# Moving the residual copy and the x2 addition into the output from the heads phase to the time-mix phase, without the x2 scratch tensor

A Trainium2 kernel in raw Bass, reviewed for correctness before it was run.

## The reference

~~~python
import numpy as np
import jax
import jax.numpy as jnp
def _softmax(x, axis=-1):
    return jax.nn.softmax(x, axis=axis)
def _gelu(x):
    return jax.nn.gelu(x, approximate=True)
def _silu(x):
    return jax.nn.silu(x)
def _sigmoid(x):
    return jax.nn.sigmoid(x)
def _layernorm(x, axis=-1, eps=1e-05):
    m = jnp.mean(x, axis=axis, keepdims=True)
    v = jnp.var(x, axis=axis, keepdims=True)
    return (x - m) / jnp.sqrt(v + eps)
def _scatter_add(tgt, idx, src, axis=0):
    return tgt.at[idx].add(src)
def _segment_sum(src, seg, n):
    return jax.ops.segment_sum(src, seg, n)
kernel_name = 'mk_prb_d1_jaxref_r4_c1c510'
def setup_inputs(seed: int=0):
    np.random.seed(seed)
    _w = jnp.asarray
    def _L0_attn_setup():
        import jax, jax.numpy as jnp
        import numpy as np
        EPS = 1e-12
        def _ln(x, g, b):
            m = x.mean(-1, keepdims=True)
            v = x.var(-1, keepdims=True)
            return (x - m) / jnp.sqrt(v + EPS) * g + b
        def _shift(x):
            return jnp.pad(x[:, :-1], ((0, 0), (1, 0), (0, 0)))
        key = jax.random.key(seed)
        ks = jax.random.split(key, 20)
        B, T, H = (4, 512, 512)
        I = 4 * H
        f32 = jnp.float32
        def gamma(k):
            return 1.0 + 0.1 * jax.random.normal(k, (H,), f32)
        def beta(k):
            return 0.1 * jax.random.normal(k, (H,), f32)
        def w(k, i, o):
            return 0.02 * jax.random.normal(k, (i, o), f32)
        return {'x': jax.random.normal(ks[0], (B, T, H), f32), 'ln1_g': gamma(ks[1]), 'ln1_b': beta(ks[2]), 'ln2_g': gamma(ks[3]), 'ln2_b': beta(ks[4]), 'tm_g': gamma(ks[5]), 'tm_b': beta(ks[6]), 'time_decay': -(0.2 + jax.random.uniform(ks[7], (H,), f32)), 'time_first': jax.random.uniform(ks[8], (H,), f32), 'Wk': w(ks[9], H, H), 'Wv': w(ks[10], H, H), 'Wr': w(ks[11], H, H), 'Wo': w(ks[12], H, H), 'bo': jnp.zeros((H,), f32), 'cm_g': gamma(ks[13]), 'cm_b': beta(ks[14]), 'Wck': w(ks[15], H, I), 'Wcv': w(ks[16], I, H), 'Wcr': w(ks[17], H, H)}
    _L0_attn_in = _L0_attn_setup()
    def _L0_ffn_setup():
        import jax, jax.numpy as jnp
        import numpy as np
        B, S, HID = (2, 512, 512)
        NUM_HEADS = 16
        HEAD_DIM = HID // NUM_HEADS
        NUM_EXPERTS = 8
        TOP_K = 2
        INTER = 1024
        EPS = 1e-05
        def _rmsnorm(x, w, eps=EPS):
            return x * jax.lax.rsqrt(jnp.mean(x * x, axis=-1, keepdims=True) + eps) * w
        def _moe(x_flat, Wr, Wg, Wu, Wd):
            T = x_flat.shape[0]
            logits = x_flat @ Wr.T
            top_logits, top_idx = jax.lax.top_k(logits, TOP_K)
            probs = jax.nn.softmax(top_logits, axis=-1)
            cw = jnp.zeros((T, NUM_EXPERTS), x_flat.dtype)
            cw = cw.at[jnp.arange(T)[:, None], top_idx].add(probs)
            hg = jnp.einsum('eih,th->eti', Wg, x_flat)
            hu = jnp.einsum('eih,th->eti', Wu, x_flat)
            y = jnp.einsum('ehi,eti->eth', Wd, jax.nn.silu(hg) * hu)
            return jnp.einsum('eth,te->th', y, cw)
        key = jax.random.key(seed)
        ks = jax.random.split(key, 12)
        sd_h = 1.0 / np.sqrt(HID)
        sd_i = 1.0 / np.sqrt(INTER)
        return {'x': jax.random.normal(ks[0], (B, S, HID), jnp.float32), 'Wq': jax.random.normal(ks[1], (HID, HID), jnp.float32) * sd_h, 'Wk': jax.random.normal(ks[2], (HID, HID), jnp.float32) * sd_h, 'Wv': jax.random.normal(ks[3], (HID, HID), jnp.float32) * sd_h, 'Wo': jax.random.normal(ks[4], (HID, HID), jnp.float32) * sd_h, 'w_ln1': jnp.ones((HID,), jnp.float32), 'w_ln2': jnp.ones((HID,), jnp.float32), 'Wr': jax.random.normal(ks[5], (NUM_EXPERTS, HID), jnp.float32) * sd_h, 'Wg': jax.random.normal(ks[6], (NUM_EXPERTS, INTER, HID), jnp.float32) * sd_h, 'Wu': jax.random.normal(ks[7], (NUM_EXPERTS, INTER, HID), jnp.float32) * sd_h, 'Wd': jax.random.normal(ks[8], (NUM_EXPERTS, HID, INTER), jnp.float32) * sd_i}
    _L0_ffn_in = _L0_ffn_setup()
    _d = {'L0_attn_x': _L0_attn_in['x'], 'L0_attn_ln1_g': _L0_attn_in['ln1_g'], 'L0_attn_ln1_b': _L0_attn_in['ln1_b'], 'L0_attn_ln2_g': _L0_attn_in['ln2_g'], 'L0_attn_ln2_b': _L0_attn_in['ln2_b'], 'L0_attn_tm_g': _L0_attn_in['tm_g'], 'L0_attn_tm_b': _L0_attn_in['tm_b'], 'L0_attn_time_decay': _L0_attn_in['time_decay'], 'L0_attn_time_first': _L0_attn_in['time_first'], 'L0_attn_Wk': _L0_attn_in['Wk'], 'L0_attn_Wv': _L0_attn_in['Wv'], 'L0_attn_Wr': _L0_attn_in['Wr'], 'L0_attn_Wo': _L0_attn_in['Wo'], 'L0_attn_bo': _L0_attn_in['bo'], 'L0_attn_cm_g': _L0_attn_in['cm_g'], 'L0_attn_cm_b': _L0_attn_in['cm_b'], 'L0_attn_Wck': _L0_attn_in['Wck'], 'L0_attn_Wcv': _L0_attn_in['Wcv'], 'L0_attn_Wcr': _L0_attn_in['Wcr'], 'L0_ffn_Wq': _L0_ffn_in['Wq'], 'L0_ffn_Wk': _L0_ffn_in['Wk'], 'L0_ffn_Wv': _L0_ffn_in['Wv'], 'L0_ffn_Wo': _L0_ffn_in['Wo'], 'L0_ffn_w_ln1': _L0_ffn_in['w_ln1'], 'L0_ffn_w_ln2': _L0_ffn_in['w_ln2'], 'L0_ffn_Wr': _L0_ffn_in['Wr'], 'L0_ffn_Wg': _L0_ffn_in['Wg'], 'L0_ffn_Wu': _L0_ffn_in['Wu'], 'L0_ffn_Wd': _L0_ffn_in['Wd']}
    _x0 = _d['L0_attn_x']
    _d['L0_attn_x'] = jax.random.normal(jax.random.fold_in(jax.random.key(seed), 1), (4, 512, 512), dtype=_x0.dtype)
    del _x0
    return _d
def reference(L0_attn_x, L0_attn_ln1_g, L0_attn_ln1_b, L0_attn_ln2_g, L0_attn_ln2_b, L0_attn_tm_g, L0_attn_tm_b, L0_attn_time_decay, L0_attn_time_first, L0_attn_Wk, L0_attn_Wv, L0_attn_Wr, L0_attn_Wo, L0_attn_bo, L0_attn_cm_g, L0_attn_cm_b, L0_attn_Wck, L0_attn_Wcv, L0_attn_Wcr, L0_ffn_Wq, L0_ffn_Wk, L0_ffn_Wv, L0_ffn_Wo, L0_ffn_w_ln1, L0_ffn_w_ln2, L0_ffn_Wr, L0_ffn_Wg, L0_ffn_Wu, L0_ffn_Wd):
    def _L0_attn_ref(x, ln1_g, ln1_b, ln2_g, ln2_b, tm_g, tm_b, time_decay, time_first, Wk, Wv, Wr, Wo, bo, cm_g, cm_b, Wck, Wcv, Wcr):
        import jax, jax.numpy as jnp
        import numpy as np
        EPS = 1e-12
        def _ln(x, g, b):
            m = x.mean(-1, keepdims=True)
            v = x.var(-1, keepdims=True)
            return (x - m) / jnp.sqrt(v + EPS) * g + b
        def _shift(x):
            return jnp.pad(x[:, :-1], ((0, 0), (1, 0), (0, 0)))
        B, T, H = x.shape
        x1 = _ln(x, ln1_g, ln1_b)
        xln = _ln(x1, tm_g, tm_b)
        xs = _shift(xln)
        mix = xln * time_first + xs * (1.0 - time_first)
        v = xln @ Wv
        r = jax.nn.sigmoid(mix @ Wr)
        dec = jnp.exp(time_decay[None, :] * (T - 1 - jnp.arange(T))[:, None])
        vmix = jnp.einsum('bth,th->bh', v, dec)[:, None, :]
        time_out = r * (vmix @ Wo + bo)
        x2 = x + time_out
        xc = _ln(_ln(x2, ln2_g, ln2_b), cm_g, cm_b)
        xcs = _shift(xc)
        kc = jnp.square(jax.nn.relu(xcs @ Wck))
        vc = kc @ Wcv
        rc = jax.nn.sigmoid(xc @ Wcr)
        return x2 + rc * vc
    def _L0_ffn_ref(x, Wq, Wk, Wv, Wo, w_ln1, w_ln2, Wr, Wg, Wu, Wd):
        import jax, jax.numpy as jnp
        import numpy as np
        B, S, HID = (2, 512, 512)
        NUM_HEADS = 16
        HEAD_DIM = HID // NUM_HEADS
        NUM_EXPERTS = 8
        TOP_K = 2
        INTER = 1024
        EPS = 1e-05
        def _rmsnorm(x, w, eps=EPS):
            return x * jax.lax.rsqrt(jnp.mean(x * x, axis=-1, keepdims=True) + eps) * w
        def _moe(x_flat, Wr, Wg, Wu, Wd):
            T = x_flat.shape[0]
            logits = x_flat @ Wr.T
            top_logits, top_idx = jax.lax.top_k(logits, TOP_K)
            probs = jax.nn.softmax(top_logits, axis=-1)
            cw = jnp.zeros((T, NUM_EXPERTS), x_flat.dtype)
            cw = cw.at[jnp.arange(T)[:, None], top_idx].add(probs)
            hg = jnp.einsum('eih,th->eti', Wg, x_flat)
            hu = jnp.einsum('eih,th->eti', Wu, x_flat)
            y = jnp.einsum('ehi,eti->eth', Wd, jax.nn.silu(hg) * hu)
            return jnp.einsum('eth,te->th', y, cw)
        b, s, hid = x.shape
        residual = x
        xn = _rmsnorm(x, w_ln1)
        q = (xn @ Wq.T).reshape(b, s, NUM_HEADS, HEAD_DIM)
        k = (xn @ Wk.T).reshape(b, s, NUM_HEADS, HEAD_DIM)
        v = (xn @ Wv.T).reshape(b, s, NUM_HEADS, HEAD_DIM)
        scale = 1.0 / np.sqrt(HEAD_DIM)
        attn = jnp.einsum('bqhd,bkhd->bhqk', q, k) * scale
        causal = jnp.tril(jnp.ones((s, s), bool))
        attn = jnp.where(causal[None, None], attn, -jnp.inf)
        attn = jax.nn.softmax(attn, axis=-1)
        h = jnp.einsum('bhqk,bkhd->bqhd', attn, v).reshape(b, s, hid)
        x = residual + h @ Wo.T
        residual = x
        xn = _rmsnorm(x, w_ln2)
        moe_out = _moe(xn.reshape(-1, hid), Wr, Wg, Wu, Wd).reshape(b, s, hid)
        return residual + moe_out
    x = L0_attn_x
    xn = _layernorm(x, axis=-1)
    x = x + _L0_attn_ref(xn, L0_attn_ln1_g, L0_attn_ln1_b, L0_attn_ln2_g, L0_attn_ln2_b, L0_attn_tm_g, L0_attn_tm_b, L0_attn_time_decay, L0_attn_time_first, L0_attn_Wk, L0_attn_Wv, L0_attn_Wr, L0_attn_Wo, L0_attn_bo, L0_attn_cm_g, L0_attn_cm_b, L0_attn_Wck, L0_attn_Wcv, L0_attn_Wcr) + _L0_ffn_ref(xn, L0_ffn_Wq, L0_ffn_Wk, L0_ffn_Wv, L0_ffn_Wo, L0_ffn_w_ln1, L0_ffn_w_ln2, L0_ffn_Wr, L0_ffn_Wg, L0_ffn_Wu, L0_ffn_Wd)
    return x
_drawn_inputs = setup_inputs
def setup_inputs(seed=0):
    import zlib
    import numpy as np
    out = dict(_drawn_inputs(seed))
    spreads = {'L0_attn_bo': (0.0, 0.494), 'L0_ffn_w_ln1': (1.0, 0.6), 'L0_ffn_w_ln2': (1.0, 0.6)}
    factors = {'L0_attn_ln1_g': 8.0,
     'L0_attn_ln1_b': 6.775,
     'L0_attn_ln2_g': 8.0,
     'L0_attn_ln2_b': 8.0,
     'L0_attn_tm_g': 8.0,
     'L0_attn_tm_b': 5.715,
     'L0_attn_time_decay': 4.97,
     'L0_attn_time_first': 8.0,
     'L0_attn_Wr': 6.826,
     'L0_attn_cm_g': 8.0,
     'L0_attn_cm_b': 8.0,
     'L0_attn_Wcr': 6.846}
    for name, (base, spread) in spreads.items():
        noise = np.random.default_rng([zlib.crc32(name.encode()), seed]).standard_normal(out[name].shape)
        drawn = base * np.exp(spread * noise) if base else spread * noise
        out[name] = jnp.asarray(drawn.astype(out[name].dtype))
    for name, factor in factors.items():
        out[name] = (out[name] * factor).astype(out[name].dtype)
    return out
~~~

## The kernel before

This version passed the check below.

Parts that the change does not touch are left out, as marked.

~~~python
from contextlib import ExitStack
import concourse.bass as bass
from concourse import mybir
F32 = mybir.dt.float32
F32R = mybir.dt.float32r
BF16 = mybir.dt.bfloat16
ALU = mybir.AluOpType
ACT = mybir.ActivationFunctionType
AX = mybir.AxisListType
P = 128
B, S, H = 4, 512, 512
TT = S // P
HC = H // P
HEADS, HD = 16, 32
E = 8
I_CM = 2048
I_MOE = 1024
CH = 256
CK = CH // P
CHUNKS_E = I_MOE // CH
T_ALL = B * TT
TILE = 256
TP = TILE // P
UNITS = (2 * B * S - E) // P + E
WIDES = 16
NARROWS = UNITS - TP * WIDES
TILES = WIDES + NARROWS
TURN_SUBS = 2 * TP + 1
MAX_UNITS = B * S // P
ROUTE = 2 * TT * E + 2 * TT
TOKENS = B * S
SUBS = (NARROWS + 1) * TURN_SUBS
I32 = mybir.dt.int32
NEG = -1.0e30
LN_EPS = 1e-5
LN12_EPS = 1e-12
RMS_EPS = 1e-5
QK_SCALE = HD ** -0.5
# ... lines 39 to 44 left out
def time_mix_phase(nc, psum, ident, d):
    MOMENTS, AFFINE = 2 * TT + 2, 2 * TT
    FIRST = MOMENTS + 1
    STATS_A = FIRST + AFFINE + MOMENTS
    STATS_C = 2 * MOMENTS + AFFINE
    signals = []
    with ExitStack() as ctx:
        def sb(name, shape, dt=F32):
            return ctx.enter_context(nc.sbuf_tensor("tm_" + name, shape, dt))
        def sem(name):
            signals.append(nc.alloc_semaphore(name="tm_" + name))
            return signals[-1]
        with ExitStack() as shared:
            w_stage = shared.enter_context(nc.sbuf_tensor("tm_w_stage", [P, 3, HC * H], F32))
# ... lines 59 to 73 left out
        x_in = sb("x_in", [P, TT, H])
        xn = sb("xn", [P, TT, H])
        t1 = sb("t1", [P, TT, H])
        xT = sb("xT", [P, HC, S + 2])
# ... lines 78 to 81 left out
        m_lo = sb("m_lo", [P, HC, S], F32R)
        x2 = sb("x2", [P, TT, H])
        xc_hi = sb("xc_hi", [P, HC, S], F32R)
        xc_lo = sb("xc_lo", [P, HC, S], F32R)
        vmix = sb("vmix", [P, HC])
        A, A_TWICE, C = range(3)
# ... lines 88 to 112 left out
        v_done = sem("v_done")
        vmix_step = sem("vmix_step")
        r_done = sem("r_done")
        r_ready = sem("r_ready")
        res_loaded = sem("res_loaded")
        x2_step = sem("x2_step")
        xc_hi_ready = sem("xc_hi_ready")
        xc_lo_ready = sem("xc_lo_ready")
        rc_done = sem("rc_done")
        rc_ready = sem("rc_ready")
        xn_out = sem("xn_out")
        x2_out = sem("x2_out")
        xc_out = sem("xc_out")
        rc_out = sem("rc_out")
        N_CONST = 6
        CONSTS = HC + 4
        R = TT + 1
        tokens = "(j p) h -> p j h"
        block = ctx.enter_context(nc.Block())
        @block.sync
        def _(sp):
            def load_x(b):
                sp.dma_start(x_in[:, :, :], d["x"][b].rearrange(tokens, p=P)).then_inc(x_loaded, 16)
            def xn_rows_out(b):
                sp.wait_ge(xn_ready, b * TT + TT)
                sp.dma_start(d["xn"][b].rearrange(tokens, p=P), xn[:, :, :]).then_inc(xn_out, 16)
            def xc_halves_out(b):
                sp.wait_ge(xc_hi_ready, b * HC + HC)
                sp.dma_start(d["xc_hi"][b], xc_hi[:, :, :].bitcast(F32)).then_inc(xc_out, 16)
                sp.wait_ge(xc_lo_ready, b * HC + HC)
                sp.dma_start(d["xc_lo"][b], xc_lo[:, :, :].bitcast(F32)).then_inc(xc_out, 16)
            def sequence(b, before, more, more2):
                sp.wait_ge(xn_out, b * 16 + 16)
                sp.dma_start(xn_res[:, :, :], d["xn"][b].rearrange(tokens, p=P)).then_inc(res_loaded, 16)
                if more:
                    xn_rows_out(b + 1)
                if more2:
                    sp.wait_ge(stat[A], (b + 1) * STATS_A + FIRST + TT)
                    load_x(b + 2)
                sp.wait_ge(x2_step, b * 2 * TT + 2 * TT)
                sp.dma_start(d["x2"][b].rearrange(tokens, p=P), x2[:, :, :]).then_inc(x2_out, 16)
                if before:
                    xc_halves_out(b - 1)
            load_x(0)
            sp.dma_start(vecs[:, :, :], d["vecs"]).then_inc(const_in, 16)
            for n in range(4):
                sp.dma_start(rows[:, n, :], d["rows"][n:n + 1, :].partition_broadcast(P)).then_inc(const_in, 16)
            sp.dma_start(bo_row[:, :], d["rows"][4:5, :]).then_inc(const_in, 16)
            for n in range(3):
                sp.dma_start(w_stage[:, n, :], d["w_tm"][n]).then_inc(w_in, 16)
            sp.dma_start(wo[:, :, :], d["w_tm"][3].rearrange("p (k n) -> p k n", k=HC)).then_inc(res_loaded, 16)
            xn_rows_out(0)
            sp.wait_ge(stat[A], FIRST + TT)
            load_x(1)
            sp.wait_ge(res_loaded, 16)
            sp.wait_ge(consts_ready, CONSTS)
            sp.wait_ge(w_lo_ready, 3)
            sequence(0, False, True, True)
            with sp.Fori(1, B - 2) as b:
                sequence(b, True, True, True)
            sequence(B - 2, True, True, False)
            sequence(B - 1, True, False, False)
            xc_halves_out(B - 1)
            sp.wait_ge(w_in, 16 * 3)
            sp.wait_ge(xn_out, 16 * B)
            sp.wait_ge(x2_out, 16 * B)
            sp.wait_ge(xc_out, 32 * (B + 1))
            sp.wait_ge(rc_out, 16 * (B + TT))
        @block.gpsimd
        def _(pool):
            pool.iota(steps_left[:, :], [[-1, S]], base=S - 1, channel_multiplier=0,
                      allow_small_or_imprecise_dtypes=True).then_inc(steps_ready, 1)
            pool.memset(minus_half[:, :, :], -0.5).then_inc(steps_ready, 1)
            pool.wait_ge(steps_ready, 2)
            def inverse_root(chain, at):
                pool.wait_ge(stat[chain], at + 2 * TT + 1)
                pool.tensor_tensor(rstd[:, chain, :], var_eps[:, chain, :], minus_half[:, 0, :],
                                   ALU.pow).then_inc(rstd_ready[chain], 1)
            def inverse_roots_x(b):
                pool.wait_ge(stat[A], b * STATS_A + 2 * TT + 2)
                pool.tensor_tensor(rstd[:, A:C, :], var_eps[:, A:C, :], minus_half[:, :, :],
                                   ALU.pow).then_inc(rstd_ready[A], 1)
            def low(dst, src, hi, hi_ready, first, step, ready):
                for c in range(HC):
                    pool.wait_ge(hi_ready, first + step * (c + 1))
                    pool.tensor_tensor(dst[:, c, :], src(c), hi[:, c, :].bitcast(F32), ALU.subtract).then_inc(ready, 1)
            def low_x(b):
                low(x_lo, lambda c: xT[:, c, 1:S + 1], x_hi, x_split, b * 3 * HC, 3, x_lo_ready)
            def low_mix(b):
                low(m_lo, lambda c: mix[:, c, :], m_hi, m_hi_ready, b * HC, 1, m_lo_ready)
            def low_xc(b, xcT):
                low(xc_lo, lambda c: xcT[:, c, :], xc_hi, xc_hi_ready, b * HC, 1, xc_lo_ready)
            def sequence(b, before, more):
                if before:
                    inverse_root(C, (b - 1) * STATS_C)
                if more:
                    inverse_roots_x(b + 1)
                if before:
                    inverse_root(C, (b - 1) * STATS_C + MOMENTS + AFFINE)
                if more:
                    inverse_root(A, (b + 1) * STATS_A + FIRST + AFFINE)
                if before:
                    low_xc(b - 1, xcT)
                if more:
                    low_x(b + 1)
                    low_mix(b + 1)
            inverse_roots_x(0)
            inverse_root(A, FIRST + AFFINE)
            low_x(0)
            low_mix(0)
            sequence(0, False, True)
            with pool.Fori(1, B - 1) as b:
                sequence(b, True, True)
            sequence(B - 1, True, False)
            inverse_root(C, (B - 1) * STATS_C)
            inverse_root(C, (B - 1) * STATS_C + MOMENTS + AFFINE)
            low_xc(B - 1, mix)
        @block.scalar
        def _(act):
            def normed(dst, src, chain, end, ready):
                act.wait_ge(stat[chain], end)
                for j in range(TT):
                    act.activation(dst[:, j, :], src[:, j, :], ACT.Identity, bias=nmr[:, chain, j:j + 1],
                                   scale=rstd[:, chain, j:j + 1]).then_inc(ready, 1)
            def norm_x(b):
                normed(xn, x_in, A, b * STATS_A + FIRST, xn_ready)
            def norm_x1(b):
                normed(t1, t1, A, (b + 1) * STATS_A, norm_ready[A])
            def norm_x2(b):
                normed(t2, t2, C, (b + 1) * STATS_C, norm_ready[C])
# ... lines 243 to 263 left out
            def gate_r(b, before):
                if before:
                    act.wait_ge(x2_out, b * 16)
                for j in range(TT):
                    act.wait_ge(r_done, b * R + j + 1)
                    act.activation(x2[:, j, :], psum[HC + j][:, :], ACT.Sigmoid).then_inc(r_ready, 1)
            def gate_rc(b, rc, last=False):
                for j in range(TT):
                    act.wait_ge(rc_done, b * TT + j + 1)
                    act.activation(rc[:, j, :], psum[HC + j][:, :], ACT.Sigmoid).then_inc(rc_ready, 1)
                    if last:
                        act.wait_ge(rc_ready, b * TT + TT + j + 1)
                        act.dma_start(d["rc"][b][j * P:(j + 1) * P, :], rc[:, j, :]).then_inc(rc_out, 16)
                if not last:
                    act.wait_ge(rc_ready, b * TT + 2 * TT)
                    act.dma_start(d["rc"][b].rearrange(tokens, p=P), rc[:, :, :]).then_inc(rc_out, 16)
            def sequence(b, before, more):
                if more:
# ... lines 282 to 315 left out
        def _(dve):
# ... lines 317 to 354 left out
            def first_moments_x2(b):
                moments(C, x2, b * STATS_C, LN12_EPS)
            def norm_x2(b):
                at = b * STATS_C
                scales(C, at + MOMENTS, b * 2)
                affine_norm(C, t2, x2, R_G2, R_B2, at + MOMENTS, C)
                moments(C, t2, at + MOMENTS + AFFINE, LN12_EPS)
            def mixed(b):
# ... lines 363 to 378 left out
            def residual(b):
                dve.wait_ge(r_done, b * R + R)
                for j in range(TT):
                    dve.wait_ge(r_ready, b * TT + j + 1)
                    dve.tensor_tensor(x2[:, j, :], x2[:, j, :], psum[0][:, :], ALU.mult).then_inc(x2_step, 1)
                dve.wait_ge(res_loaded, b * 16 + 32)
                for j in range(TT):
                    dve.wait_ge(x2_step, b * 2 * TT + j + 1)
                    dve.tensor_tensor(x2[:, j, :], x2[:, j, :], xn_res[:, j, :], ALU.add).then_inc(x2_step, 1)
                dve.wait_ge(x2_step, b * 2 * TT + 2 * TT)
            def sequence(b, before, more, more2):
                if more:
# ... lines 391 to 437 left out
        def _(pe):
# ... lines 439 to 470 left out
            def time_row(b):
# ... lines 472 to 474 left out
                pe.matmul(psum[0][:, :], lhsT=ones_row[:, :], rhs=bo_row[:, :], start=False,
                          stop=True).then_inc(r_done, 1)
            def rc(b):
                pe.wait_ge(xc_lo_ready, b * HC + HC)
                by_token(2, xc_hi, xc_lo, rc_done)
            def sequence(b, before, more):
# ... lines 481 to 488 left out
                if more:
                    pe.wait_ge(x2_step, b * 2 * TT + TT)
                    turn_x(b + 1)
                if before:
# ... lines 493 to 509 left out
class Router:
    MEMBER, SLOTS, DONE = 1, 38 + E, 50 + E
    MASKS, CONSTS = 5, 10
    def __init__(self, nc, ctx, routing):
        def sb(nm, shape, dt=F32):
            return ctx.enter_context(nc.sbuf_tensor("rt_" + nm, shape, dt))
# ... lines 516 to 563 left out
    def use(self, ctx, rank_bank, total_bank, raw):
        def sem(nm):
            return ctx.enter_context(self.nc.semaphore("rt_" + nm))
# ... lines 567 to 715 left out
def heads_phase(nc, psum, ident, causal, routing, first_tile, route, d):
    N = B * HEADS
    LAG = 5
    SLOTS = 8
    SET = 4
    PAIRS = HEADS // 2
    PAIR = 2 * HD
    V_SLOTS = 3
    O_SLOTS = 6
    RAW = 6
    STACK = 3 * HD
    DEEP = 4
    CHUNKS = I_CM // (DEEP * P)
    STEPS = N + LAG + 2
    FIRST_PROJ = HEADS + LAG + 1
    V_HI_COLS, V_HI_STEP, V_HI_TILE = 7 * HD, 4 * HD, 3 * HD
    V_LO_COLS, V_LO_STEP, V_LO_TILE = 3 * HD, 2 * HD, HD
    S_PARTS = (((3, 0),), ((2, 0), (0, 3 * P)), ((1, 0),))
    T_PARTS = (((0, 0),), ((3, 0), (1, P)), ((2, 0),))
    T_COLS = (512, 512, 256)
    T_AT = {0: 0, 3: S, 1: S + P, 2: 2 * S}
    PT_COLS = sum(T_COLS)
# ... lines 738 to 750 left out
    def step_of(k):
# ... lines 752 to 754 left out
        return STEPS
    order, fresh, slices = [], [], []
    def lay_out():
        placed = 0
        for m in range(DEEP):
            slices.append(("up", 0, 0, m))
        for n in range(B * CHUNKS):
            b, c = divmod(n, CHUNKS)
            downs = [("down", b, c, m) for m in range(DEEP)]
            block = []
            for m in range(DEEP):
                block.append(("up", b, c, m))
                here = len(order) + len(block)
                if m < DEEP - 1 and placed < B and step_of(here) >= HEADS * placed + FIRST_PROJ:
                    cut = m + 1
                    for i in range(cut):
                        mine = [("proj", placed, 0, q) for q in range(DEEP) if q * cut // DEEP == i]
                        fresh.append([len(slices) + q for q in range(len(mine))])
                        slices.extend(mine)
                    for i in range(DEEP):
                        block.append(("proj", placed, 0, i))
                        fresh.append([])
                    rest = DEEP - cut
# ... lines 778 to 786 left out
            for m in range(DEEP):
                block.append(downs[m])
                if n + 1 < B * CHUNKS:
                    fresh.append([len(slices)])
                    slices.append(("up", *divmod(n + 1, CHUNKS), m))
                else:
                    fresh.append([])
            order.extend(block)
        assert placed == B and len(fresh) == len(order) == B * 2 * DEEP * CHUNKS + B * TT
    lay_out()
    PIECES = len(order)
    ups_before = [sum(o[0] == "up" for o in order[:k]) for k in range(PIECES + 1)]
    sums_before = [k - ups_before[k] for k in range(PIECES + 1)]
    adds_before = [B + sum(o[0] == "proj" or o[0] == "down" and o[2] == CHUNKS - 1 for o in order[:k])
                   for k in range(PIECES + 1)]
    slice_at = {w: n for n, w in enumerate(slices)}
    proj_at = [order.index(("proj", b, 0, 0)) for b in range(B)]
    assert proj_at[B - 1] == pieces_before(STEPS)
    square_at, scale_at, turn_at, logits_at = {}, {}, {}, {}
    choose_at, odds_at, weigh_at = {}, {}, {}
    for b in range(B):
        k0 = proj_at[b]
        slow = 2 if b < B - 1 else 1
        for j in range(TT):
            square_at[k0 + 1 + j] = b, j
            scale_at[k0 + 2 + slow * j] = b, j
# ... lines 813 to 819 left out
    TAIL = proj_at[B - 1]
# ... lines 821 to 824 left out
    with ExitStack() as ctx:
        def sb(name, shape, dt=F32):
            return ctx.enter_context(nc.sbuf_tensor("hd_" + name, shape, dt))
        def sem(name):
            return ctx.enter_context(nc.semaphore("hd_" + name))
# ... lines 830 to 834 left out
        with ExitStack() as same:
            p_full, o, relu, a = (same.enter_context(nc.sbuf_tensor("hd_" + n, shape, F32)) for n, shape in (
# ... lines 837 to 912 left out
        xn_in = sem("xn_in")
        sq_ready = sem("sq_ready")
        mean_ready = sem("mean_ready")
        rstd_ready = sem("rstd_ready")
        norm_ready = sem("norm_ready")
        rows_out = [sem(f"rows_out{n}") for n in range(2)]
        rows_turned = sem("rows_turned")
        xT_ready = sem("xT_ready")
        logits_done = sem("logits_done")
        logits_taken = sem("logits_taken")
        routed = sem("routed")
        odds_ready = sem("odds_ready")
        x_out = sem("x_out")
        added = sem("added")
        table_filled = sem("table_filled")
        table_in = sem("table_in")
        sent = sem("sent")
        first_in = sem("first_in")
        first_rows = sem("first_rows")
        CONSTS = 6
        S_BANK, T_BANK = psum[0:2], psum[2:4]
        o_bank, misc_bank = psum[4], psum[7]
        def up_bank(k):
            return psum[4] if k >= TAIL and ups_before[k] % 2 else psum[5]
        def sum_bank(k):
            return psum[0] if k >= TAIL and sums_before[k] % 2 else psum[6]
        tokens = "(j p) h -> p j h"
        x_cols = slice(2, S + 2)
        def pieces(s):
# ... lines 942 to 944 left out
        def _(sp):
            def load_slice(w):
                kind, b, c, m = slices[w]
                src = {"up": d["w_up"][c * DEEP + m], "down": d["w_dn"][c * DEEP + m],
                       "proj": d["w_o"][m]}[kind]
                sp.dma_start(raw[:, w % RAW, :], src).then_inc(raw_in[w % RAW], 16)
            def load_slot(g):
# ... lines 952 to 960 left out
            def load_xn(b):
                sp.dma_start(xp[:, :, :], d["xn"][b].rearrange(tokens, p=P)).then_inc(xn_in, 16)
            def load_gate(b, j):
                n = b * TT + j
                sp.dma_start(gate[:, n % 2, :], d["rc"][b, j * P:(j + 1) * P, :]).then_inc(gate_in[n % 2], 16)
            load_slice(0)
            load_slot(0)
# ... lines 968 to 975 left out
                sp.wait_ge(w_lo_ready, w + 1)
                load_slice(w + RAW)
                load_slot(w + 2)
            sp.dma_start(vecs[:, :, :], d["vecs"]).then_inc(const_in, 16)
            sp.dma_start(wr[:, :, :], d["w_r"]).then_inc(const_in, 16)
            for g in range(DEEP + 2, SLOTS):
                load_slot(g)
            load_v(0)
            load_v(1)
            load_xn(0)
            for j in range(2):
                load_gate(0, j)
            for b in range(B):
                sp.dma_start(d["out"][b * S:(b + 1) * S, :].rearrange("(p r) h -> p (r h)", p=P),
                             d["x"][b].rearrange("(p r) h -> p (r h)", p=P)).then_inc(x_out, 16)
            def follow(k):
                for w in fresh[k]:
                    if w + RAW < len(slices):
                        sp.wait_ge(w_lo_ready, w + 1)
                        load_slice(w + RAW)
                kind, b, c, m = order[k]
                if kind == "up" and c == CHUNKS - 1 and m == DEEP - 1 and b + 1 < B:
                    sp.wait_ge(up_done, ups_before[k] + 1)
                    load_mix(b + 1)
                if kind == "down" and c == CHUNKS - 1 and b * TT + m + 2 < B * TT:
                    sp.wait_ge(gated, b * TT + m + 1)
                    load_gate(*divmod(b * TT + m + 2, TT))
            for s in range(STEPS):
# ... lines 1004 to 1011 left out
                if s % HEADS == 0 and 2 * HEADS <= s:
                    b = s // HEADS - 1
                    sp.wait_ge(norm_ready, b * TT)
                    sp.wait_ge(added, 16 * adds_before[proj_at[b - 1] + TT])
                    load_xn(b)
            for k in range(TAIL, PIECES):
                follow(k)
                if k == proj_at[B - 1] + TT:
                    sp.wait_ge(turned_done, 3 * N)
                    sp.dma_start(first_tile[2][:, :, :], d["vecs"]).then_inc(first_in, 16)
            sp.wait_ge(sent, B * 32 * TT)
            sp.dma_start(routing[0][:, :, :], d["table"].rearrange("(p s) w -> p s w", p=P)).then_inc(table_in, 16)
            sp.wait_ge(route.step, route.DONE)
            e = sp.value_load(routing[1][0:1, 0:1], min_val=0, max_val=E - 1)
            sp.dma_start(first_tile[1][:, :], d["w_moe"][e * CHUNKS_E]).then_inc(first_in, 16)
            sp.wait_ge(first_in, 16 * 2)
            sp.wait_ge(first_rows, 16 * TP)
            sp.wait_ge(x_out, 16 * B)
            for n in range(2):
                sp.wait_ge(rows_out[n], 16 * B * TT // 2)
        @block.gpsimd
        def _(pool):
            pool.memset(v_hi[:, :, :, :].bitcast(F32), 0.0).then_inc(consts_ready, 1)
            pool.memset(v_lo[:, :, :, :].bitcast(F32), 0.0).then_inc(consts_ready, 1)
            pool.wait_ge(consts_ready, 2)
            for place in range(2):
                at = 2 * HD + place * V_HI_STEP
                pool.memset(v_hi[:, :, :, at:at + HD].bitcast(F32), 1.0).then_inc(consts_ready, 1)
            pool.iota(prefer[:, :], [[-1, E]], base=E, channel_multiplier=0,
                      allow_small_or_imprecise_dtypes=True).then_inc(consts_ready, 1)
            pool.memset(minus_half[:, :], -0.5).then_inc(consts_ready, 1)
            pool.wait_ge(consts_ready, CONSTS)
            pool.wait_ge(x_out, 16 * B)
            for b in range(B):
                pool.dma_start(d["out"][b * S:(b + 1) * S, :].rearrange("(p r) h -> p (r h)", p=P),
                               d["x2"][b].rearrange("(p r) h -> p r h", p=P), accum_op=ALU.add, max_dma_last_dim=4 * H).then_inc(added, 16)
            def add_rows(k, b, j, src):
                pool.wait_ge(added, 16 * adds_before[k])
                at = b * S + j * P
                pool.dma_start(d["out"][at:at + P, :], src[:, j, :], accum_op=ALU.add, max_dma_last_dim=4 * H).then_inc(added, 16)
            def cut(i, part):
                pool.wait_ge(exp_ready, 3 * i + part + 1)
                at = (0, S, 2 * S)[part]
                blocks = len(T_PARTS[part])
                pool.affine_select(out=p_full[:, i % 2, at:at + blocks * P], in_=p_full[:, i % 2, at:at + blocks * P],
                                   compare_op=ALU.is_ge, fill=0.0, base=0, pattern=[[0, blocks], [1, P]],
                                   channel_multiplier=-1).then_inc(cut_ready, 1)
            def inverse_root(k):
                if k in square_at:
                    b, j = square_at[k]
                    pool.wait_ge(mean_ready, b * TT + j + 1)
                    pool.tensor_tensor(rstd[:, j:j + 1], mean_sq[:, j:j + 1], minus_half[:, :], ALU.pow).then_inc(rstd_ready, 1)
            def add(k):
                kind, b, c, j = order[k]
                if kind == "proj":
                    pool.wait_ge(sum_taken, sums_before[k] + 1)
                    add_rows(k, b, j, xp)
                if kind == "down" and c == CHUNKS - 1:
                    pool.wait_ge(gated, b * TT + j + 1)
                    add_rows(k, b, j, acc)
# ... lines 1072 to 1089 left out
            for k in range(TAIL, PIECES):
# ... lines 1091 to 1099 left out
                if k == count_at + 2:
                    pool.wait_ge(table_filled, 16)
                    pool.wait_ge(route.step, route.SLOTS)
                    for b in range(B):
                        for t in range(TT):
                            for n in range(2):
                                pool.indirect_dma_start(
                                    out=d["table"],
                                    out_offset=bass.IndirectOffsetOnAxis(ap=route.places[:, n, b, t:t + 1], axis=0),
                                    in_=route.pair[:, n, b, t, :], in_offset=None).then_inc(sent, 16)
            pool.wait_ge(table_in, 16)
            for j in range(TP):
                pool.indirect_dma_start(
                    out=first_tile[0][:, j, :], out_offset=None, in_=d["rows_in"].rearrange("b s h -> (b s) h"),
                    in_offset=bass.IndirectOffsetOnAxis(ap=routing[0][:, j, 0:1], axis=0),
                    bounds_check=TOKENS - 1, oob_is_err=False).then_inc(first_rows, 16)
            pool.wait_ge(added, 16 * adds_before[PIECES])
        @block.scalar
        def _(act):
            def weight(w):
                kind, b, c, m = slices[w]
                act.wait_ge(raw_in[w % RAW], w // RAW * 16 + 16)
                if kind == "up":
                    n = (b * CHUNKS + c) * DEEP + m - DEEP
                    if n >= 0:
                        act.wait_ge(up_done, n + 1)
                    dst = up_hi[:, m, :, :].rearrange("p k n -> p (k n)")
                else:
                    k = order.index((kind, b, c, 0))
                    if sums_before[k]:
                        act.wait_ge(sum_done, sums_before[k])
                    dst = down_hi[:, m, :]
                act.activation(dst, raw[:, w % RAW, :], ACT.Copy).then_inc(w_hi_ready, 1)
            def begin(k):
                kind, b, c, m = order[k]
                if kind == "up":
                    n = ups_before[k]
# ... lines 1137 to 1151 left out
            def finish(k):
                kind, b, c, m = order[k]
                if kind == "up":
                    n = ups_before[k]
                    act.wait_ge(a_full, n + 1)
                    act.activation(a_hi[:, m, :], a[:, m, :], ACT.Copy).then_inc(a_hi_ready, 1)
                if k in square_at:
                    b, j = square_at[k]
                    act.wait_ge(sum_taken, sums_before[proj_at[b]] + j + 1)
                    if b or j:
                        act.wait_ge(sq_ready, b * TT + j)
                    act.activation(junk[:, :], xp[:, j, :], ACT.Square,
                                   accum_out=sq[:, j:j + 1]).then_inc(sq_ready, 1)
                if k in scale_at:
# ... lines 1166 to 1173 left out
                    act.wait_ge(norm_ready, n + 1)
                    act.dma_start(d["rows_in"][b, j * P:(j + 1) * P, :], rows[:, j % 2, :]).then_inc(rows_out[n % 2], 16)
                if k in odds_at:
                    b = odds_at[k]
# ... lines 1178 to 1253 left out
        def _(dve):
# ... lines 1255 to 1262 left out
            def begin(k):
# ... lines 1264 to 1272 left out
                if kind == "down" and c == 0:
                    if b:
                        dve.wait_ge(added, 16 * adds_before[order.index(("down", b - 1, CHUNKS - 1, m)) + 1])
                    dve.tensor_copy(acc[:, m, :], sum_bank(k)[:, :]).then_inc(sum_taken, 1)
                elif kind == "down":
# ... lines 1278 to 1422 left out
        def _(pe):
# ... lines 1424 to 1486 left out
            def total(k, left_hi, left_lo, j, ready):
# ... lines 1488 to 1498 left out
                last.then_inc(sum_done, 1)
            def down(k, b, c, j):
                def ready(q):
                    pe.wait_ge(w_lo_ready, slice_at["down", b, c, q] + 1)
                    pe.wait_ge(a_lo_ready, ups_before[k] - DEEP + q + 1)
                total(k, lambda q: a_hi[:, q, :], lambda q: a_lo[:, q, :], j, ready)
            def project(k, b, j):
                def ready(q):
                    pe.wait_ge(w_lo_ready, slice_at["proj", b, 0, q] + 1)
                    pe.wait_ge(o_lo_ready, b * HC + q + 1)
                total(k, lambda q: o_hi[:, (b * HC + q) % O_SLOTS, :], lambda q: o_lo[:, (b * HC + q) % O_SLOTS, :], j, ready)
# ... lines 1510 to 1576 left out
def experts_phase(nc, psum, ident, routing, first_tile, d):
    C = CHUNKS_E
    WU, WD = HC * CH, 2 * HC * CH
    WW = WD + CK * H
    TURNS = NARROWS
    WIDE_A, WIDE_B, NARROW = range(3)
    PER_TURN = 3 * C
    LAST = TILES * C - TURNS * PER_TURN
    JS = (TP, TP, 1)
    SUB_AT = (0, TP, 2 * TP)
    ADDED = 16 * TURN_SUBS
    ADDED_FIRST = ADDED
    TAKEN = 3
    table, experts = routing
    first_x, first_w, gain = first_tile
    with ExitStack() as ctx:
        def sb(nm, shape, dt=F32):
            return ctx.enter_context(nc.sbuf_tensor("ex_" + nm, shape, dt))
        def sem(nm):
            return ctx.enter_context(nc.semaphore("ex_" + nm))
# ... lines 1597 to 1639 left out
        UP_PARTS = (slice(0, WU), slice(WU, WD))
        DOWN = slice(WD, WW)
# ... lines 1642 to 1680 left out
        def _(pool):
# ... lines 1682 to 1686 left out
            def fetch(pos, turn, count):
                at = slice(SUB_AT[pos], SUB_AT[pos] + JS[pos])
                pool.tensor_copy(fetch_at[:, at, :],
                                 table[:, bass.ds(turn * TURN_SUBS + SUB_AT[pos], JS[pos]), :]).then_inc(fetch_at_ready, 1)
                pool.wait_ge(fetch_at_ready, count)
                pool.tensor_tensor(idle[:, 1:2], idle[:, 0:1], idle[:, 0:1], ALU.add)
# ... lines 1693 to 1708 left out
            def take_places(chunk):
                pos = chunk.pos
                at = slice(SUB_AT[pos], SUB_AT[pos] + JS[pos])
                pool.tensor_copy(add_at[:, at, :],
                                 table[:, bass.ds(chunk.turn * TURN_SUBS + SUB_AT[pos], JS[pos]), :]).then_inc(add_at_ready, 1)
            def step(chunk, more):
                ahead = chunk.next(2)
# ... lines 1716 to 1911 left out
        def _(pe):
# ... lines 1913 to 1955 left out
            def turn_a(chunk):
# ... lines 1957 to 1965 left out
                i.then_inc(a_turned, 1)
            def down(chunk):
                pe.wait_ge(wd_lo_ready, chunk.g + 1)
                if chunk.narrow:
# ... lines 1970 to 2004 left out
def project_phase(nc, psum, ident, d):
    N_W = 3
    with ExitStack() as ctx:
        def sb(name, shape, dt=F32):
            return ctx.enter_context(nc.sbuf_tensor("pj_" + name, shape, dt))
        def sem(name):
            return ctx.enter_context(nc.semaphore("pj_" + name))
# ... lines 2012 to 2054 left out
        def _(sp):
            def load_x(b):
                sp.dma_start(xn[:, :, :], d["xn"][b].rearrange(tokens, p=P)).then_inc(xn_loaded, 16)
            def features_out(src, which, groups, b, out):
                for part in range(HC):
# ... lines 2060 to 2090 left out
        def _(act):
            def squares(b):
                act.wait_ge(xn_loaded, b * 16 + 16)
                for j in range(TT):
                    act.activation(junk[:, j, :], xn[:, j, :], ACT.Square, accum_out=sq[:, j:j + 1]).then_inc(sq_ready, 1)
            def scaled(b):
                act.wait_ge(rstd_ready, b + 1)
                for j in range(TT):
                    act.activation(xn[:, j, :], xn[:, j, :], ACT.Copy, scale=rstd[:, j:j + 1]).then_inc(norm_ready, 1)
            def high_w(n):
                act.wait_ge(w_in[n], 16)
# ... lines 2102 to 2174 left out
        def _(pe):
            def turn(b):
                pe.wait_ge(norm_ready, b * TT + TT)
                for c in range(HC):
                    if b:
                        pe.wait_ge(q_lo_ready, (b - 1) * HC + c + 1)
                    for j in range(TT):
                        i = pe.transpose(psum[HC + c][:, j * P:(j + 1) * P], xn[:, j, c * P:(c + 1) * P], ident)
                    i.then_inc(x_turned, 1)
            def by_feature(n, b, bank, done):
# ... lines 2185 to 2214 left out
def constants(nc, ident, causal, d):
    with ExitStack() as ctx:
        filled = ctx.enter_context(nc.semaphore("c_filled"))
        block = ctx.enter_context(nc.Block())
        @block.gpsimd
        def _(pool):
            pool.memset(ident[:, :], 0.0).then_inc(filled, 1)
            pool.memset(causal[:, :], 0.0).then_inc(filled, 1)
            pool.wait_ge(filled, 2)
            pool.affine_select(out=ident[:, :], in_=ident[:, :], compare_op=ALU.not_equal, fill=1.0, base=0,
                               pattern=[[-1, P]], channel_multiplier=1).then_inc(filled, 1)
            pool.affine_select(out=causal[:, S - P:S], in_=causal[:, S - P:S], compare_op=ALU.is_ge, fill=NEG, base=0,
                               pattern=[[-1, P]], channel_multiplier=1).then_inc(filled, 1)
            pool.wait_ge(filled, 4)
def build(nc, d):
    for name, shape in (("xn", [B, S, H]), ("x2", [B, S, H]), ("rc", [B, S, H]), ("rows_in", [B, S, H]),
                        ("xc_hi", [B, P, HC, S]), ("xc_lo", [B, P, HC, S]),
                        ("qk", [B, HC, 3 * HD, HC, 2, S]), ("v", [B, P, TT, H])):
        d[name] = nc.dram_tensor("scratch_" + name, shape, F32, kind="Internal").ap()
    d["table"] = nc.dram_tensor("scratch_table", [P * SUBS, 2], I32, kind="Internal").ap()
    with ExitStack() as ctx:
        psum = [ctx.enter_context(nc.psum_tensor(f"bank{n}", [P, 512], F32)) for n in range(8)]
        ident = ctx.enter_context(nc.sbuf_tensor("ident", [P, P], F32))
        causal = ctx.enter_context(nc.sbuf_tensor("causal", [P, S], BF16))
        routing = (ctx.enter_context(nc.sbuf_tensor("table", [P, SUBS, 2], I32)),
                   ctx.enter_context(nc.sbuf_tensor("experts", [P, TILES], I32)))
        def first_tensors(scope, name):
            return (scope.enter_context(nc.sbuf_tensor(name + "_x", [P, TP, H], F32)),
                    scope.enter_context(nc.sbuf_tensor(name + "_w", [P, 2 * HC * CH + CK * H], F32)),
                    scope.enter_context(nc.sbuf_tensor(name + "_gain", [P, 8, HC], F32)))
# ... lines 2245 to 2253 left out
def kernel(**inputs):
# ... lines 2255 to 2258 left out
    def in_tiles(w):
        k = w.shape[0] // P
        return w.reshape(k, P, -1).transpose(1, 0, 2).reshape(P, -1)
    def up_chunks(w):
# ... lines 2263 to 2286 left out
    d = {n[3:]: nc.dram_tensor(n, a.shape, F32, kind="ExternalInput").ap() for n, a in arrays.items()}
    d["out"] = nc.dram_tensor("out", [TOKENS + TILE, H], F32, kind="ExternalOutput").ap()
# ... lines 2289 to 2292 left out
~~~

## The change

The time-mix phase used to store x2 to a DRAM scratch tensor. The heads phase then copied x into the output and added x2 to it from that scratch. Now the sync queue copies each batch of x into the output during the time-mix phase, and the GpSimd queue adds x2 straight from SBUF with an accumulating DMA ordered by a new semaphore `x_copied`. This drops the scratch tensor with its store and reload, and the heads phase starts without waiting for four copies and four additions.

~~~diff
--- before.py
+++ after.py
@@ -121,8 +121,9 @@
         rc_done = sem("rc_done")
         rc_ready = sem("rc_ready")
         xn_out = sem("xn_out")
         x2_out = sem("x2_out")
+        x_copied = sem("x_copied")
         xc_out = sem("xc_out")
         rc_out = sem("rc_out")
         N_CONST = 6
         CONSTS = HC + 4
@@ -148,10 +149,10 @@
                     xn_rows_out(b + 1)
                 if more2:
                     sp.wait_ge(stat[A], (b + 1) * STATS_A + FIRST + TT)
                     load_x(b + 2)
-                sp.wait_ge(x2_step, b * 2 * TT + 2 * TT)
-                sp.dma_start(d["x2"][b].rearrange(tokens, p=P), x2[:, :, :]).then_inc(x2_out, 16)
+                sp.dma_start(d["out"][bass.ds(b * S, S), :].rearrange("(p r) h -> p (r h)", p=P),
+                             d["x"][b].rearrange("(p r) h -> p (r h)", p=P)).then_inc(x_copied, 16)
                 if before:
                     xc_halves_out(b - 1)
             load_x(0)
             sp.dma_start(vecs[:, :, :], d["vecs"]).then_inc(const_in, 16)
@@ -174,9 +175,9 @@
             sequence(B - 1, True, False, False)
             xc_halves_out(B - 1)
             sp.wait_ge(w_in, 16 * 3)
             sp.wait_ge(xn_out, 16 * B)
-            sp.wait_ge(x2_out, 16 * B)
+            sp.wait_ge(x_copied, 16 * B)
             sp.wait_ge(xc_out, 32 * (B + 1))
             sp.wait_ge(rc_out, 16 * (B + TT))
         @block.gpsimd
         def _(pool):
@@ -201,10 +202,16 @@
             def low_mix(b):
                 low(m_lo, lambda c: mix[:, c, :], m_hi, m_hi_ready, b * HC, 1, m_lo_ready)
             def low_xc(b, xcT):
                 low(xc_lo, lambda c: xcT[:, c, :], xc_hi, xc_hi_ready, b * HC, 1, xc_lo_ready)
+            def add_x2(b):
+                pool.wait_ge(x_copied, b * 16 + 16)
+                pool.wait_ge(x2_step, b * 2 * TT + 2 * TT)
+                pool.dma_start(d["out"][bass.ds(b * S, S), :].rearrange(tokens, p=P), x2[:, :, :], accum_op=ALU.add,
+                               max_dma_last_dim=4 * H).then_inc(x2_out, 16)
             def sequence(b, before, more):
                 if before:
+                    add_x2(b - 1)
                     inverse_root(C, (b - 1) * STATS_C)
                 if more:
                     inverse_roots_x(b + 1)
                 if before:
@@ -223,11 +230,13 @@
             sequence(0, False, True)
             with pool.Fori(1, B - 1) as b:
                 sequence(b, True, True)
             sequence(B - 1, True, False)
+            add_x2(B - 1)
             inverse_root(C, (B - 1) * STATS_C)
             inverse_root(C, (B - 1) * STATS_C + MOMENTS + AFFINE)
             low_xc(B - 1, mix)
+            pool.wait_ge(x2_out, 16 * B)
         @block.scalar
         def _(act):
             def normed(dst, src, chain, end, ready):
                 act.wait_ge(stat[chain], end)
@@ -796,9 +805,9 @@
     lay_out()
     PIECES = len(order)
     ups_before = [sum(o[0] == "up" for o in order[:k]) for k in range(PIECES + 1)]
     sums_before = [k - ups_before[k] for k in range(PIECES + 1)]
-    adds_before = [B + sum(o[0] == "proj" or o[0] == "down" and o[2] == CHUNKS - 1 for o in order[:k])
+    adds_before = [sum(o[0] == "proj" or o[0] == "down" and o[2] == CHUNKS - 1 for o in order[:k])
                    for k in range(PIECES + 1)]
     slice_at = {w: n for n, w in enumerate(slices)}
     proj_at = [order.index(("proj", b, 0, 0)) for b in range(B)]
     assert proj_at[B - 1] == pieces_before(STEPS)
@@ -921,9 +930,8 @@
         logits_done = sem("logits_done")
         logits_taken = sem("logits_taken")
         routed = sem("routed")
         odds_ready = sem("odds_ready")
-        x_out = sem("x_out")
         added = sem("added")
         table_filled = sem("table_filled")
         table_in = sem("table_in")
         sent = sem("sent")
@@ -984,11 +992,8 @@
             load_v(1)
             load_xn(0)
             for j in range(2):
                 load_gate(0, j)
-            for b in range(B):
-                sp.dma_start(d["out"][b * S:(b + 1) * S, :].rearrange("(p r) h -> p (r h)", p=P),
-                             d["x"][b].rearrange("(p r) h -> p (r h)", p=P)).then_inc(x_out, 16)
             def follow(k):
                 for w in fresh[k]:
                     if w + RAW < len(slices):
                         sp.wait_ge(w_lo_ready, w + 1)
@@ -1025,9 +1030,8 @@
             e = sp.value_load(routing[1][0:1, 0:1], min_val=0, max_val=E - 1)
             sp.dma_start(first_tile[1][:, :], d["w_moe"][e * CHUNKS_E]).then_inc(first_in, 16)
             sp.wait_ge(first_in, 16 * 2)
             sp.wait_ge(first_rows, 16 * TP)
-            sp.wait_ge(x_out, 16 * B)
             for n in range(2):
                 sp.wait_ge(rows_out[n], 16 * B * TT // 2)
         @block.gpsimd
         def _(pool):
@@ -1040,14 +1044,11 @@
             pool.iota(prefer[:, :], [[-1, E]], base=E, channel_multiplier=0,
                       allow_small_or_imprecise_dtypes=True).then_inc(consts_ready, 1)
             pool.memset(minus_half[:, :], -0.5).then_inc(consts_ready, 1)
             pool.wait_ge(consts_ready, CONSTS)
-            pool.wait_ge(x_out, 16 * B)
-            for b in range(B):
-                pool.dma_start(d["out"][b * S:(b + 1) * S, :].rearrange("(p r) h -> p (r h)", p=P),
-                               d["x2"][b].rearrange("(p r) h -> p r h", p=P), accum_op=ALU.add, max_dma_last_dim=4 * H).then_inc(added, 16)
             def add_rows(k, b, j, src):
-                pool.wait_ge(added, 16 * adds_before[k])
+                if adds_before[k]:
+                    pool.wait_ge(added, 16 * adds_before[k])
                 at = b * S + j * P
                 pool.dma_start(d["out"][at:at + P, :], src[:, j, :], accum_op=ALU.add, max_dma_last_dim=4 * H).then_inc(added, 16)
             def cut(i, part):
                 pool.wait_ge(exp_ready, 3 * i + part + 1)
@@ -2226,9 +2227,9 @@
             pool.affine_select(out=causal[:, S - P:S], in_=causal[:, S - P:S], compare_op=ALU.is_ge, fill=NEG, base=0,
                                pattern=[[-1, P]], channel_multiplier=1).then_inc(filled, 1)
             pool.wait_ge(filled, 4)
 def build(nc, d):
-    for name, shape in (("xn", [B, S, H]), ("x2", [B, S, H]), ("rc", [B, S, H]), ("rows_in", [B, S, H]),
+    for name, shape in (("xn", [B, S, H]), ("rc", [B, S, H]), ("rows_in", [B, S, H]),
                         ("xc_hi", [B, P, HC, S]), ("xc_lo", [B, P, HC, S]),
                         ("qk", [B, HC, 3 * HD, HC, 2, S]), ("v", [B, P, TT, H])):
         d[name] = nc.dram_tensor("scratch_" + name, shape, F32, kind="Internal").ap()
     d["table"] = nc.dram_tensor("scratch_table", [P * SUBS, 2], I32, kind="Internal").ap()
~~~

## The check

The check is the build for the chip, then a run in the instruction-level simulator with its race detector on. The run must end, and the outputs must be finite and agree with the reference within bounds. The ways it can end:

A. it passes
B. a data race: two accesses to the same memory (SBUF, PSUM or DRAM) that nothing orders, a PSUM bank conflict among them
C. a semaphore race: a wait that different increments can meet, or an increment or clear that is not ordered with a wait and can change what the wait sees
D. deadlock or hang: instructions wait on each other for ever, whether the build finds the cycle, the simulator stops, or the run times out
E. NaN or inf turns up in an output or on the way
F. wrong values: finite, but they differ from the reference by more than the check allows
G. a read of memory that was never written or still holds another tile's data, or an access out of bounds
H. the build refuses the kernel: no space, an operand or instruction that the hardware rules do not allow, or a check of the builder such as low-precision accumulation
I. the chip stops the program with an error

## The review, before the run

**Least trusted: the wait that left the sync queue.** The old `sequence(b)` had `sp.wait_ge(x2_step, b * 2 * TT + 2 * TT)` before the x2 store. That wait also held the sync engine until `residual(b)` was over, and `residual(b)` reads `xn_res`. The next trip opens with `sp.dma_start(xn_res[:, :, :], ...)`, which overwrites the same single buffer. The wait moved to GpSimd in `add_x2`, so the question is what now orders that load.

Trip 0 to trip 1 on sync, with TT = 4, FIRST = 11 and STATS_A = 29:
- Trip 0 issues the load of `xn_res` for batch 0, which takes `res_loaded` from 16 to 32.
- It waits `xn_ready` ≥ 8, stores xn(1), waits `stat[A]` ≥ 44, loads x(2) and issues the copy with no wait.
- `before` is False, so there is no `xc_halves_out`.
- Trip 1 waits `xn_out` ≥ 32 and issues the load of `xn_res` for batch 1.

All these waits concern the normalisation of batch 1. None needs `residual(0)`, unless DVE runs that residual before the A chain of batch 1.

DVE's `sequence` is not shown, but the visible code points the other way. xn is reloaded from DRAM because `norm_x(b + 1)` replaces it before the residual. The old sync order also put the `stat[A]` wait before the `x2_step` wait. GpSimd's trip 0 contains no `add_x2`, so it supplies no edge either.

DVE's read of `xn_res` for batch 0, after `res_loaded` ≥ 32, is therefore unordered with the second load. If the second load lands early, x2 of batch 0 receives xn of batch 1.

For b ≥ 1, `xc_halves_out(b - 1)` may imply the residual through DVE or PE order. Trip 0 has no such cover.

**Semaphores sharing increments.** For `res_loaded` the question is whether two DMAs can be in flight while DVE waits for 32. The Trainium skill's "DMA: Bandwidth & Descriptors" page warns that such a wait can be met by the later DMA's early completions.

`x_copied` was checked trip by trip:
- copy(1) and copy(2) follow `xn_ready` of batches 2 and 3. Those depend on GpSimd's `inverse_roots_x`, issued after `add_x2` has waited for the earlier copy.
- copy(3) has `more` False. It follows only `xn_out` ≥ 64 and the earlier trip, so copy(2) may still be in flight. `add_x2(2)` waits for 48, which is doubtful too, but later in time.

**x2 reuse.** `gate_r(b)` waits `x2_out` ≥ 16b, now incremented by the accumulating DMA. `add_x2(b)` waits `x2_step` ≥ 8b + 8 before reading. Safe.

**Deadlock.** `add_x2(b - 1)` heads GpSimd's trip b, after `low_mix(b)`, which r(b) needs. It needs only the residual and copy of trip b − 1. `inverse_root(C, ...)` behind it needs that residual as well. No cycle found.

**Output tensor.** Each accumulate waits `x_copied` ≥ 16b + 16 for its own rows. GpSimd ends with `pool.wait_ge(x2_out, 16 * B)` and sync with `x_copied` ≥ 64, so the heads phase starts on finished rows. Safe, apart from the doubt above about copy(2) and copy(3).

**Counts in the heads phase.** `adds_before` loses its B offset together with the four additions on `added`. The zero case is guarded by `if adds_before[k]`. `x_out` and its waits go together. Consistent.

**Shapes and rules.** The copy has 128 partitions with equal patterns on both sides. The accumulate is issued from GpSimd with fp32 on both sides, in the form `add_rows` already uses. `bass.ds(b * S, S)` suits the loop variable and stays inside `out`. No visible reader of `d["x2"]` remains.

**Numerics.** The sum order x + x2 + rest is unchanged.

A data race is likelier to appear first than a semaphore race.

Chances: A 8%, B 60%, C 22%, D 3%, E 1%, F 3%, G 1%, H 2%, I 0%.

Forecast: B

## The result

The version failed with a data race.

~~~text
RaceCondition: Single-core race (core 0)
READ(tm_xn_res) without proper synchronization with prior op WRITE(tm_xn_res) that updates tm_res_loaded to 48, but this READ only waited on tm_res_loaded >= 32. The prior op is SDMA packets on HWDGE queue of SP (qSPDynamicHW) engines 0,1,2,3,4,5,6,7,8,9,10,11,12,13,14,15 (#17 on engine 0).
Prior Instruction I-108 :  SP DMACopy wait:S[tm_xn_out]>=32 out=[dt.float32@tm_xn_res_set:[[2048, 128], [512, 4], [1, 512]]] in=[dt.float32@scratch_xn_set+262144:[[512, 128], [65536, 4], [1, 512]]] queue=qSPDynamicHW mode=Copy oob_is_err=True cce_op=AluOpType.bypass single_packet=False ant_dge_precooked=True  update:S[tm_res_loaded]+=16
Current Instruction I-767 : DVE TensorTensor wait:S[tm_x2_step]>=1 out=[dt.float32@tm_x2_set:[[2048, 128], [1, 512]]] in=[dt.float32@tm_x2_set:[[2048, 128], [1, 512]], dt.float32@tm_xn_res_set:[[2048, 128], [1, 512]]] op=AluOpType.add  update:S[tm_x2_step]++1
~~~

## The repair

A later version passed the same check. Against the failing version:

~~~diff
--- before.py
+++ after.py
@@ -144,20 +144,23 @@
                 sp.dma_start(d["xc_lo"][b], xc_lo[:, :, :].bitcast(F32)).then_inc(xc_out, 16)
             def sequence(b, before, more, more2):
                 sp.wait_ge(xn_out, b * 16 + 16)
                 sp.dma_start(xn_res[:, :, :], d["xn"][b].rearrange(tokens, p=P)).then_inc(res_loaded, 16)
                 if more:
                     xn_rows_out(b + 1)
                 if more2:
                     sp.wait_ge(stat[A], (b + 1) * STATS_A + FIRST + TT)
                     load_x(b + 2)
+                if before:
+                    sp.wait_ge(x_copied, b * 16)
                 sp.dma_start(d["out"][bass.ds(b * S, S), :].rearrange("(p r) h -> p (r h)", p=P),
                              d["x"][b].rearrange("(p r) h -> p (r h)", p=P)).then_inc(x_copied, 16)
+                sp.wait_ge(x2_step, b * 2 * TT + 2 * TT)
                 if before:
                     xc_halves_out(b - 1)
             load_x(0)
             sp.dma_start(vecs[:, :, :], d["vecs"]).then_inc(const_in, 16)
             for n in range(4):
                 sp.dma_start(rows[:, n, :], d["rows"][n:n + 1, :].partition_broadcast(P)).then_inc(const_in, 16)
             sp.dma_start(bo_row[:, :], d["rows"][4:5, :]).then_inc(const_in, 16)
             for n in range(3):
                 sp.dma_start(w_stage[:, n, :], d["w_tm"][n]).then_inc(w_in, 16)
~~~

## Why

**The fault.** `xn_res` is one buffer of TT × H per partition. Sync fills it each trip with `sp.dma_start(xn_res[:, :, :], d["xn"][b].rearrange(tokens, p=P)).then_inc(res_loaded, 16)`. DVE empties it in `residual(b)`, whose adds read `xn_res[:, j, :]`.

The old sync sequence held `sp.wait_ge(x2_step, b * 2 * TT + 2 * TT)` for the x2 store. That wait also stopped sync until the last add of `residual(b)` was done, so the next trip could not refill `xn_res` too soon. The change moved the wait to GpSimd with `add_x2`, and nothing on sync replaced it.

**Matching the message.** `res_loaded` reaches 16 with the load of `wo`, 32 with batch 0's load and 48 with batch 1's. I-108 waits `tm_xn_out` ≥ 32, which is `b * 16 + 16` for b = 1. Its source offset 262144 is 512 × 512, the start of batch 1. It is therefore the load that opens the trip b = 1.

I-767 waits `tm_x2_step` ≥ 1, which is `b * 2 * TT + j + 1` for b = 0 and j = 0. It is the first add of `residual(0)`, and its batch's load is the one that reaches 32.

**Order of events.**
- Trip 0 on sync issues batch 0's load.
- It waits for `xn_ready` ≥ 8 and stores xn(1).
- It waits for `stat[A]` ≥ 44 and loads x(2).
- It issues the copy to `out` without waiting.
- Trip 1 waits only for xn(1) to be stored, then issues the second load.

None of these waits names `residual(0)`. In the run the second load is the prior operation when the add reads, and the add's wait for 32 cannot cover a write that ends at 48. A wait for 48 would be no cure, because the buffer would then hold batch 1.

**The repair.** The line that removes the fault is `sp.wait_ge(x2_step, b * 2 * TT + 2 * TT)` after the copy. The last add of `residual(b)` brings `x2_step` to that value, so the next load is issued only after every read of `xn_res`. `residual(b)` waits for batch b's load before its adds, so only one load counts on `res_loaded` at a time. This is a real cure, not a silenced report.

The other addition, `sp.wait_ge(x_copied, b * 16)` under `if before:`, has nothing to do with this message. It lets only one copy count on `x_copied` at a time. It matters at least for copy(3). That copy is in a trip where `more` is False, and neither the store of xn(3) nor `residual(2)` depends on copy(2) having landed. Copies 1 and 2 were already ordered, through `xn_ready` and the wait in `add_x2`.

**Not settled.** No run shows the repair with only one of its two waits, so it is not known whether the checker would have objected to `x_copied`. Whether later trips also raced on `xn_res` depends on DVE's `sequence`, which is left out; the report names this one conflict.

## On a chip

Yes: the second load can overwrite `xn_res` before or while DVE adds it, so x2 of batch 0 would silently take rows of batch 1. This rests on the code, and on the Trainium skill's "Trainium Architecture — The Big Picture" page, which calls unsynchronised concurrent access to the same memory a real hazard. How often it would strike on a chip was not run.

## The review in hindsight

The review was right in letter and in place. The deciding step was asking what else the deleted sync wait had held: "That wait also held the sync engine until `residual(b)` was over, and `residual(b)` reads `xn_res`." It then listed every wait between the two loads and counted `res_loaded` from 16 to 32, which leaves 48 for the second load, as the tool reported.

It inferred that DVE runs batch 1's A chain before `residual(0)` from the reload of xn and from the old order of sync's waits. The run bears this out as far as sync's wait for `stat[A]` ≥ 44 reaches, since the load of batch 1 came before the first add.

Its doubt about copy(3) running beside copy(2) is the one that the repair's `x_copied` wait closes, though no run shows it failing by itself. It placed the memory conflict ahead of a shared-semaphore race, and the memory conflict is what the tool reported.

## What to carry to other kernels

When a wait is moved to another engine with the operation it served, list everything later in the old queue that relied on it, especially the next trip's refill of a single buffer. The wait for data to arrive does not protect that data from the following load: where the consumer computes on another engine than the one that issues the loads, the next load must be ordered after the consumer's last read, by a wait of the producer's own or through another that implies it. Also check that at most one DMA at a time counts on a semaphore waited for in steps of 16, because a later transfer's early completions can fill an earlier one's count.
